# A change to a kernel

A Trainium2 kernel in raw Bass. Each change is traced through the code before it is run; then its result is given, and at the end why.

## The inputs

From the reference program:

~~~python
kernel_name = 'mk_prb_d1_jaxref_r8_00d929'
~~~

The reference program's inputs, by name, type and shape:

~~~text
L0_attn_x: float32 [32, 256, 128]
L0_attn_Wq: float32 [128, 128]
L0_attn_bq: float32 [128]
L0_attn_Wk: float32 [128, 128]
L0_attn_bk: float32 [128]
L0_attn_Wv: float32 [128, 128]
L0_attn_bv: float32 [128]
L0_attn_Wm: float32 [128, 128]
L0_attn_bm: float32 [128]
L0_ffn_w_ln1: float32 [128]
L0_ffn_Wq: float32 [128, 1024]
L0_ffn_Wkva: float32 [128, 48]
L0_ffn_Wkvb: float32 [16, 512]
L0_ffn_Wo: float32 [1024, 128]
L0_ffn_w_ln2: float32 [128]
L0_ffn_Wgate: float32 [128, 8]
L0_ffn_expert_bias: float32 [8]
L0_ffn_Wg: float32 [8, 128, 64]
L0_ffn_Wu: float32 [8, 128, 64]
L0_ffn_Wd: float32 [8, 64, 128]
L0_ffn_sWg: float32 [1, 128, 64]
L0_ffn_sWu: float32 [1, 128, 64]
L0_ffn_sWd: float32 [1, 64, 128]
~~~

## The kernel

This version passes the check below. Parts that the changes do not touch are left out, as marked.

~~~python
from contextlib import ExitStack
import struct
import numpy as np
import concourse.bass as bass
from concourse import mybir
F32 = mybir.dt.float32
F32R = mybir.dt.float32r
BF16 = mybir.dt.bfloat16
ALU = mybir.AluOpType
ACT = mybir.ActivationFunctionType
AX = mybir.AxisListType
H = 16
D = 128
S = 256
EPS = 1e-5
BIG = -1e30
TWO_ONES = struct.unpack("f", struct.pack("I", 0x3F803F80))[0]
WIDE = [(0, 0), (0, 1), (0, 2), (0, 3), (1, 2), (1, 3)]
RUNS = (((0, 0, 2), (2, 0, 1), (3, 0, 1), (4, 1, 2)), ((0, 0, 2), (2, 1, 2), (4, 0, 1), (5, 0, 1)))
UNITS = [(kt, qt, 8 * hh) for hh in range(2) for kt, qt in ((0, 0), (0, 1), (1, 1))]
class Seen:
    def __init__(self, e):
        self.e, self.had = e, {}
    def wait_ge(self, sem, value):
        if self.had.get(id(sem), 0) < value:
            self.had[id(sem)] = value
            self.e.wait_ge(sem, value)
def bc(ap, n):
    return ap.unsqueeze(1).broadcast_to([ap.shape[0], n, ap.shape[1]])
def bl(ap, n):
    return ap.unsqueeze(len(ap.shape)).broadcast_to([*ap.shape, n])
def build(nc, I, out, NB):
    with ExitStack() as ctx:
        def sb(name, shape, dt=F32):
            return ctx.enter_context(nc.sbuf_tensor(name, shape, dt))
        def sem(name):
            return ctx.enter_context(nc.semaphore(name))
        MX = ctx.enter_context(nc.psum_tensor("psm", [128, 2, 512], F32))
        EX = ctx.enter_context(nc.psum_tensor("pse", [128, 2, 512], F32))
        PV = ctx.enter_context(nc.psum_tensor("psv", [128, 512], F32))
        MISC = [ctx.enter_context(nc.psum_tensor(f"ps{i}", [128, 512], F32)) for i in range(3)]
# ... lines 42 to 53 left out
        PT = [PTs[:, i] for i in range(4)]
# ... lines 55 to 76 left out
        pri = sb("pri", [128, 8])
        wgs = sb("wgs", [128, 2, 640], F32R)
        wus = sb("wus", [128, 2, 512], F32R)
        wds = sb("wds", [128, 5, 128])
# ... lines 81 to 91 left out
        OT = [sb(f"OT{i}", [128, 512]) for i in range(2)]
        rden = [sb(f"rden{i}", [128, 16]) for i in range(2)]
        AT = sb("AT", [128, 2, 128])
        BT = sb("BT", [128, 2, 256])
        aT = sb("aT", [128, 768])
        x2T = aT[:, 0:512]
        yy = sb("yy", [128, 4, 128])
        zz = [sb(f"zz{i}", [128, 4, 128]) for i in range(2)]
        x2 = sb("x2", [128, 512], F32R)
        x2lo = sb("x2lo", [128, 512], F32R)
        hT = sb("hT", [128, 5, 512])
# ... lines 103 to 112 left out
        scrA = [nc.dram_tensor(f"scrA{i}", (2, 2, 24, 8, S), BF16).ap() for i in range(2)]
        scrB = [nc.dram_tensor(f"scrB{i}", (2, 96, 8, S), F32).ap() for i in range(2)]
# ... lines 115 to 129 left out
        s_pb0, s_tr, s_pb1, s_pb2, s_kt, s_ks, s_km, s_mk = (sem(n) for n in ("s_pb0", "s_tr", "s_pb1", "s_pb2", "s_kt", "s_ks", "s_km", "s_mk"))
        s_y, s_z, s_sq, s_ms, s_x2, s_xl = (sem(n) for n in ("s_y", "s_z", "s_sq", "s_ms", "s_x2", "s_xl"))
        s_dd, s_ee, s_cm, s_th, s_h = (sem(n) for n in ("s_dd", "s_ee", "s_cm", "s_th", "s_h"))
        s_half, s_k1, s_ksi, s_wa, s_wn, s_wb, s_sa, s_sb = (
            sem(n) for n in ("s_half", "s_k1", "s_ksi", "s_wa", "s_wn", "s_wb", "s_sa", "s_sb"))
        s_bv = sem("s_bv")
        s_v, s_g = sem("s_v"), sem("s_g")
# ... lines 137 to 143 left out
        TH = (0, 1, 3, 4, 2)
        WQK, WIDB, WX, WKK, WN, WMASK, WV = range(1, 8)
        WGU, WSEL, WD, WGW = 3, 4, 5, 6
        use, turns, ends = {}, [0] * 3, [(-99, 0)] * 3
        def claim(w, now, hold, *task):
            i = ends.index(min(ends))
            assert ends[i][0] <= now, task
            ends[i] = now + hold, len(use)
            use[task] = i, turns[i]
            if turns[i]:
                w.wait_ge(s_free[i], turns[i])
            turns[i] += 1
            return MISC[i], s_full[i]
        def arrived(w, *task):
            i, n = use[task]
            w.wait_ge(s_full[i], n + 1)
            return MISC[i], s_free[i]
        def released(w, *task):
            i, n = use[task]
            w.wait_ge(s_free[i], n + 1)
        def unit(br, b, u):
            return 12 * b + 6 * br + u
        def seeds(g):
            return 4 * (g // 12) + 2 * (g % 12 // 3 - 2) + g % 3 // 2 + 1
        block = ctx.enter_context(nc.Block())
        @block.tensor
        def _(e):
            w = Seen(e)
            now = 0
            def mm(o, l, r, start, stop):
                return e.matmul(o, l, r, start=start, stop=stop, skip_group_check=True)
            def mm3(o, l, r, start, stop):
                mm(o, l[0], r[0], start, False)
                mm(o, l[0], r[1], False, False)
                return mm(o, l[1], r[0], False, stop)
            def pair_scores(b, bk, u, K, start):
                s = b % 2
                kt, qt, h0 = UNITS[u]
                keys, queries = slice(128 * kt, 128 * kt + 128), slice(128 * qt, 128 * qt + 128)
                for j in range(4):
                    for i in range(2):
                        rows = slice(64 * i, 64 * i + K)
                        t = mm(bk[:, i, 128 * j:128 * j + 128], ksA[s][rows, h0 // 2 + j, keys], qsA[s][rows, h0 // 2 + j, queries],
                               start and j == 0, True)
                return t
            def mask_one(bk, whole):
                w.wait_ge(s_wa, WMASK)
                for i in range(2):
                    r, o = slice(32 * i, 32 * i + 32), bk[:, i].rearrange("p (h q) -> p h q", h=4)
                    for j in range(4):
                        q = slice(0 if whole else 32 * j, 32 * j + 32)
                        mm(o[32 * j:32 * j + 32, :, q], identb[r, r], bc(later32[r, 128 - (q.stop - q.start):], 4), True, True)
            def max_one(b, u):
                w.wait_ge(d_ar[b % 2], 256 * (b // 2 + 1))
                pair_scores(b, MX, u, 48, UNITS[u][0] != UNITS[u][1]).then_inc(s_mx, 1)
            def max_mask(b, u):
                if b or u:
                    w.wait_ge(s_mr, unit(0, b, u))
                if UNITS[u][0] == UNITS[u][1]:
                    mask_one(MX, False)
            def exp_mask(b, u):
                if b or u:
                    w.wait_ge(s_pt, unit(0, b, u))
                if UNITS[u][0] == UNITS[u][1]:
                    mask_one(EX, True)
            def exp_one(b, u):
                w.wait_ge(d_c[0], 32 * (b + 1))
                pair_scores(b, EX, u, 50, UNITS[u][0] != UNITS[u][1]).then_inc(s_ex, 1)
            def max_two(b, u):
# ... lines 213 to 218 left out
                for i in range(2):
                    o = MX[:, i].rearrange("p (h g q) -> p h g q", h=8, g=2)
                    r = qsB[s][:, 8 * i:8 * i + 8, 64 * q0:64 * q0 + 64].rearrange("p h (g q) -> p h g q", g=2)
                    if kt == q0 // 2:
                        for j in range(2):
                            mm(o[:, :, j, :], ksm[:, 2 * (q0 % 2) + j], r[:, :, j, :], j == 0, False)
                    else:
                        mm(MX[:, i].rearrange("p (h q) -> p h q", h=8), ksm[:, 4], qsB[s][:, 8 * i:8 * i + 8, 64 * q0:64 * q0 + 64], True, False)
            def exp_two(b, u):
                g, s, (kt, qt, h0) = unit(1, b, u), b % 2, UNITS[u]
                w.wait_ge(s_pt, g)
                w.wait_ge(d_c[1], 32 * (b + 1))
                w.wait_ge(d_on, 32)
                for i in range(2):
                    if kt == qt:
                        w.wait_ge(s_sd, 2 * seeds(g) - 1 + i)
                    h = 8 * i + h0 // 2
                    mm(EX[:, i].rearrange("p (h q) -> p h q", h=4), ks1[s][:, 128 * kt:128 * kt + 128],
                       qsB[s][:, h:h + 4, 128 * qt:128 * qt + 128], kt != qt, False)
            def low_products(b, bk, kt, heads, queries):
                s = b % 2
                for i in range(2):
                    r, h = slice(64 * i, 64 * i + 48), slice(8 * i + heads.start, 8 * i + heads.stop)
                    t = mm(bk[:, i].rearrange("p (h q) -> p h q", h=heads.stop - heads.start), ks2[s][r, 128 * kt:128 * kt + 128],
                           qsB[s][r, h, queries], False, True)
                return t
            def max_low(b, u):
                kt, q0 = WIDE[u]
                low_products(b, MX, kt, slice(0, 8), slice(64 * q0, 64 * q0 + 64)).then_inc(s_mx, 1)
            def exp_low(b, u):
                kt, qt, h0 = UNITS[u]
                low_products(b, EX, kt, slice(h0 // 2, h0 // 2 + 4), slice(128 * qt, 128 * qt + 128)).then_inc(s_ex, 1)
            def pv_half(br, b, hh):
# ... lines 252 to 257 left out
                for u in range(3 * hh, 3 * hh + 3):
                    kt, qt, h0 = UNITS[u]
                    for i in range(8):
                        a, j = divmod(i, 4)
                        v = vA[b % 3][:, kt, h0 + i, :] if br == 0 else vB[b % 3][:, kt, :]
                        c = 256 * a + 128 * qt
                        t = mm(PV[32 * j:32 * j + (9, 17)[br], c:c + 128], v,
                               PT[unit(br, b, u) % 4][:, a, 128 * j:128 * j + 128], u == 3 * hh and a == 0, True)
                t.then_inc(s_pv, 1)
            def join_max(br, b):
                bk, f = claim(w, now, 0, "join", br, b)
                w.wait_ge(s_rm, 2 * b + br + 1)
                e.transpose(bk[:, 0:128], R0[br][:].rearrange("p h q -> p (h q)"), ident[:]).then_inc(f, 1)
            def norm(br, b, hh):
                n = 4 * b + 2 * br + hh
                bk, f = claim(w, now, 0, "norm", br, b, hh)
                w.wait_ge(s_ot, n + 1)
                for qt in range(2):
                    for a in range(2):
                        c = 256 * qt + 128 * a
                        t = e.transpose(bk[:, c:c + 128], OT[n % 2][:, 256 * a + 128 * qt:256 * a + 128 * qt + 128], ident[:])
                t.then_inc(f, 1)
            def prep_x(b):
                bk, f = claim(w, now, 0, "x", b)
                w.wait_ge(s_xn, b + 1)
                w.wait_ge(d_w[0], 64)
                for i in range(2):
                    e.transpose(bk[:, 128 * i:128 * i + 128], xn[b % 4][:, i, :], ident[:])
                for i in range(2):
                    t = e.transpose(bk[:, 256 + 128 * i:384 + 128 * i], h1[:, i, :], ident[:])
                t.then_inc(f, 1)
            xnT, h1T = [xs2[:, u, 0:256] for u in range(2)], [xs2[:, u, 256:512] for u in range(2)]
            def prep_qk(b):
                bk, f = claim(w, now, 0, "qk", b)
                released(w, "x", b)
                w.wait_ge(s_wa, WQK)
                mm3(bk[:, 0:256], [wqk[:, u, 0:128] for u in range(2)], xnT, True, True)
                mm3(bk[:, 256:512], [wqk[:, u, 128:256] for u in range(2)], xnT, False, True).then_inc(f, 1)
            def prep_nope(b):
                bk, f = claim(w, now, 0.5, "np", b)
                w.wait_ge(s_wa, WN)
                mm3(bk[:, 0:256], [wqx[:, u, 0:128] for u in range(2)], h1T, True, True)
                mm3(bk[:, 256:512], [wqx[:, u, 128:256] for u in range(2)], h1T, False, True).then_inc(f, 1)
            def prep_v(b):
                bk, f = claim(w, now, 0, "v", b)
                w.wait_ge(s_wa, WV)
                wv = wvA[:].rearrange("p u c -> p (u c)")
                for i in range(2):
                    for x in range(2):
                        t = mm(bk[:, 256 * i:256 * i + 256], xnT[x][:, 128 * i:128 * i + 128], wv, i == 0 and x == 0, x == 1)
                t.then_inc(f, 1)
            def prep_rope(b, a):
                bk, f = claim(w, now, 0, "rope", a, b)
                w.wait_ge(s_wa, WX)
                mm3(bk[:, 0:256], [wqx[:, u, 256 + 128 * a:384 + 128 * a] for u in range(2)], h1T, True, True)
                mm3(bk[:, 256:512], [wqx[:, u, 512 + 128 * a:640 + 128 * a] for u in range(2)], h1T, False, True).then_inc(f, 1)
            def prep_kk(b):
                bk, f = claim(w, now, 0, "kk", b)
                w.wait_ge(s_wa, WKK)
                mm3(bk[0:112, 0:256], [wkk[:, u, 0:112] for u in range(2)], h1T, True, True)
                mm3(bk[0:112, 256:512], [wkk[:, u, 112:224] for u in range(2)], h1T, False, True).then_inc(f, 1)
            def prep_k2(b):
                bk, f = claim(w, now, 0, "k2", b)
                w.wait_ge(s_kt, b + 1)
                for i in range(2):
                    t = e.transpose(bk[:, 16 * i:16 * i + 16], kt_[0:16, 0, 128 * i:128 * i + 128], ident[0:16, 0:16])
                t.then_inc(f, 1)
            def tail_in(b):
                bk, f = claim(w, now, 0, "ta", b)
                released(w, "norm", 1, b, 1)
                for qt in range(2):
                    t = e.transpose(bk[:, 128 * qt:128 * qt + 128], AT[:, qt, :], ident[:])
                t.then_inc(f, 1)
                bk, f = claim(w, now, 0, "tb", b)
                for a in range(2):
                    for qt in range(2):
                        c = 256 * a + 128 * qt
                        t = e.transpose(bk[:, c:c + 128], BT[:, qt, 128 * a:128 * a + 128], ident[:])
                t.then_inc(f, 1)
            def tail_out(b):
                bk, f = claim(w, now, 0, "to", b)
                released(w, "tb", b)
                released(w, "wvt")
                for qt in range(2):
                    mm(bk[:, 128 * qt:128 * qt + 128], aT[:, 128 * qt:128 * qt + 128], wmA[:], qt == 0, True)
                for qt in range(2):
                    mm(bk[:, 256 + 128 * qt:384 + 128 * qt], aT[:, 256 + 128 * qt:384 + 128 * qt], wvo[:, 0], False, False)
                    t = mm(bk[:, 256 + 128 * qt:384 + 128 * qt], aT[:, 512 + 128 * qt:640 + 128 * qt], wvo[:, 1], False, True)
                t.then_inc(f, 1)
            xx = [x2[:], x2lo[:]]
            def moe_x(p):
                bk, f = claim(w, now, 0, "mx", p)
                w.wait_ge(s_x2, p + 1)
                for i in range(4):
                    t = e.transpose(bk[:, 128 * i:128 * i + 128], th[0][:, 128 * i:128 * i + 128], ident[:])
                t.then_inc(f, 1)
            def moe_gate(p):
                bk, f = claim(w, now, 0.5, "gate", p)
                released(w, "mx", p)
                w.wait_ge(s_wb, WGW)
                for i in range(4):
                    t = mm(bk[:, 8 * i:8 * i + 8], x2T[:, 128 * i:128 * i + 128], gw[:], i == 0, True)
                t.then_inc(f, 1)
            def moe_c(p):
                bk, f = claim(w, now, 0, "ct", p)
                w.wait_ge(s_cm, p + 1)
                cc = rt[:, 9:11].rearrange("p a i x -> p (a i x)").rearrange("p (i x) -> p i x", i=4)
                for i in range(4):
                    t = e.transpose(bk[0:16, 128 * i:128 * i + 128], cc[:, i, :], ident[:])
                t.then_inc(f, 1)
            def moe_sel(p, f):
                bk, s = claim(w, now, 0, "sel", f, p)
                released(w, "ct", p)
                w.wait_ge(s_wb, WSEL)
                mm(bk[:], selr[:, f, :], ct2[:], True, True).then_inc(s, 1)
            def moe_g(p, f):
                bk, s = claim(w, now, 0, "g", f, p)
                w.wait_ge(s_wb, WGU)
                w.wait_ge(s_xl, p + 1)
                mm3(bk[:], [wgs[:, u, 128 * f:128 * f + 128] for u in range(2)], xx, True, True).then_inc(s, 1)
            def moe_u(p, f):
                bk, s = claim(w, now, 0, "u", f, p)
                mm3(bk[:], [wus[:, u, 128 * f:128 * f + 128] for u in range(2)], xx, True, True).then_inc(s, 1)
            def moe_d(p, fs):
                if fs[0] == 4:
                    wd[0] = claim(w, now, 2, "wd", p)
                    w.wait_ge(s_wb, WD)
                bk, s = wd[0]
                for f in fs:
                    M = 128 if f < 4 else 64
                    if f < 4:
                        w.wait_ge(s_h, 4 * p + f + 1)
                    else:
                        released(w, "g", 4, p)
                    t = mm(bk[:], wds[0:M, f, :], hT[0:M, f, :], f == 4, f == 3)
                if fs[-1] == 3:
                    t.then_inc(s, 1)
            wd = [None]
            def moe_t(p):
                bk, f = claim(w, now, 0, "mt", p)
                released(w, "wd", p)
                for i in range(4):
                    t = e.transpose(bk[:, 128 * i:128 * i + 128], dT[:, 128 * i:128 * i + 128], ident[:])
                t.then_inc(f, 1)
            def setup_wn():
                bk, f = claim(w, now, 0, "wn")
                w.wait_ge(d_w[1], 96)
                for g in range(4):
                    t = mm(bk[:, 64 * g:64 * g + 64], raw[:, g, :], raw2[:, g, :], g == 0, g == 3)
                t.then_inc(f, 1)
            def setup_wvo():
                bk, f = claim(w, now, 1, "wv")
                w.wait_ge(d_w[2], 64)
                w.wait_ge(d_w[3], 192)
                for g in range(4):
                    t = mm(bk[:, 64 * g:64 * g + 64], raw3[:, g, :], raw2[:, g, :], g == 0, g == 3)
                t.then_inc(f, 1)
            def setup_wvt():
                bk, f = claim(w, now, 1, "wvt")
                released(w, "wv")
                for a in range(2):
                    t = e.transpose(bk[:, 128 * a:128 * a + 128], aT[:, 128 * a:128 * a + 128], ident[:])
                t.then_inc(f, 1)
            def setup_row():
                bk, f = claim(w, now, 1, "row")
                w.wait_ge(s_bv, 1)
                mm(bk[:, 0:128], sq[:, 0:128], wmA[:], True, True).then_inc(f, 1)
            now = -30
            prep_x(0)
            prep_qk(0)
            setup_wn()
            now = -28
            prep_nope(0)
            prep_v(0)
            prep_rope(0, 0)
            now = -26
            prep_rope(0, 1)
            prep_kk(0)
            for c in range(-1, NB + 3):
                n1, n2, q = c + 1, c + 2, c // 2 - 1
                even, odd = c % 2 == 0, c % 2 == 1
                p = q
                before, body, soon, soon3 = 1 <= c <= NB, 0 <= c < NB, c + 2 < NB, c + 3 < NB
                moe, done = 0 <= p < NB // 2, 1 <= p <= NB // 2
                for k in range(12):
                    now = 12 * c + k
                    br, u = divmod(k, 6)
                    if k == 0 and even and done:
                        moe_d(p - 1, (4, 0))
                    if k == 1:
                        if soon:
                            prep_x(n2)
                        if before:
                            pv_half(1, c - 1, 1)
                    if k == 2:
                        if even and done:
                            moe_d(p - 1, (2, 3))
                        if odd and moe:
                            moe_c(p)
                    if k == 3 and odd and moe:
                        moe_g(p, 4)
                    if k == 4 and body:
                        pv_half(0, c, 0)
                    if k == 5 and body:
                        norm(0, c, 0)
                    if k == 6:
                        if soon:
                            prep_rope(n2, 0)
                        if odd and moe:
                            moe_sel(p, 0)
                        if soon:
                            prep_v(n2)
                    if k == 7:
                        if n1 < NB:
                            join_max(0, n1)
                        if soon:
                            prep_kk(n2)
                        if odd and moe:
                            moe_sel(p, 1)
                    if k == 8:
                        if body:
                            norm(0, c, 1)
                        if odd and moe:
                            moe_g(p, 2)
                    if k == 9:
                        if even and moe:
                            moe_g(p, 0)
                        if odd and moe:
                            moe_sel(p, 2)
                    if k == 11 and odd and moe:
# ... lines 488 to 563 left out
        def _(e):
            w = Seen(e)
            own = [0]
            def step(i):
                own[0] += 1
                i.then_inc(s_v, 1)
            def after():
                w.wait_ge(s_v, own[0])
            def stats(b):
                c, o = slice(2 * (b % 6), 2 * (b % 6) + 2), 2 * (b % 4)
                w.wait_ge(d_x[b // 2 % 3], 16 * (b // 6 + 1))
                for i in range(2):
                    step(e.bn_stats(st[:, o + i, :], xs[:, 2 * (b % 6) + i, :]))
                    after()
                    step(e.bn_aggr(mv[:, o + i, :], st[:, o + i, :]))
                after()
                step(e.tensor_copy(sm[:, 6, c], mv[:, o:o + 2, 0]))
                e.tensor_scalar(sm[:, 0, c], mv[:, o:o + 2, 1], EPS, None, ALU.add).then_inc(s_st1, 1)
            def stats2(b):
                c, o = slice(2 * (b % 6), 2 * (b % 6) + 2), 2 * (b % 4)
                w.wait_ge(s_pw1, b + 1)
                step(e.tensor_tensor(sm[:, 2, c], sm[:, 1, c], sm[:, 1, c], ALU.mult))
                after()
                step(e.tensor_tensor(sm[:, 3, c], sm[:, 2, c], mv[:, o:o + 2, 1], ALU.mult))
                after()
                e.tensor_scalar(sm[:, 7, c], sm[:, 3, c], EPS, None, ALU.add).then_inc(s_st2, 1)
            def prep_n(b):
                c = slice(2 * (b % 6), 2 * (b % 6) + 2)
                w.wait_ge(s_pw2, 1)
                step(e.tensor_tensor(sm[:, 5, c], sm[:, 1, c], sm[:, 4, c], ALU.mult))
                after()
                for i in range(2):
                    j = 2 * (b % 6) + i
                    e.tensor_scalar(xn[b % 4][:, i, :], xs[:, j, :], sm[:, 6, j:j + 1], sm[:, 1, j:j + 1], ALU.subtract, ALU.mult)
                    t = e.tensor_scalar(h1[:, i, :], xs[:, j, :], sm[:, 6, j:j + 1], sm[:, 5, j:j + 1], ALU.subtract, ALU.mult)
                t.then_inc(s_xn, 1)
            def prep_xlo(b):
                bk, f = arrived(w, "x", b)
                w.wait_ge(s_xt, b + 1)
                e.tensor_tensor(xs2[:, 1], bk[:], xs2[:, 0].bitcast(F32), ALU.subtract).then_inc(f, 1)
            def prep_a0(b):
                released(w, "qk", b)
                if b >= 1:
                    w.wait_ge(d_aw[(b - 1) % 2], 64 * ((b - 1) // 2 + 1))
                e.tensor_copy(pA[:, 0], fA[:]).then_inc(s_pa0, 1)
            def prep_a1(b):
                w.wait_ge(s_ra, b + 1)
                e.tensor_copy(pA[:, 1], rA[:]).then_inc(s_pa1, 1)
            def prep_blo(b):
                bk, f = arrived(w, "np", b)
                w.wait_ge(s_pb0, b + 1)
                e.tensor_tensor(pB[:, 1, 0], bk[:].rearrange("p (a t) -> p a t", a=2), pB[:, 0, 0].bitcast(F32), ALU.subtract).then_inc(f, 1)
            def prep_rope(b, a):
                bk, f = arrived(w, "rope", a, b)
                bk3 = bk[:].rearrange("p (a t) -> p a t", a=2)
                w.wait_ge(d_w[2], 64)
                w.wait_ge(s_pa2, b + 1)
                if b >= 1:
                    w.wait_ge(s_pb2, b)
                e.tensor_tensor(tc_[:, a], bk3, bc(cs4[:, 0], 2), ALU.mult)
                e.tensor_tensor(ts_[:, a, 1], bk3[:, 0, :], cs4[:, 1, :], ALU.mult)
                e.tensor_tensor(ts_[:, a, 0], bk3[:, 1, :], cs4[:, 2, :], ALU.mult).then_inc(f, 1)
            def prep_v(b):
                bk, f = arrived(w, "v", b)
                if b >= 3:
                    w.wait_ge(s_pv, 4 * (b - 2))
                v = bk[:].rearrange("p (i u h d) -> p i h d u", i=2, u=2, h=H)
                e.tensor_reduce(vA[b % 3][:, :, :, 0:8], v, AX.X, ALU.add).then_inc(f, 1)
            def prep_k2(b):
                bk, f = arrived(w, "k2", b)
                if b >= 3:
                    w.wait_ge(s_pv, 4 * (b - 2))
                e.tensor_copy(vB[b % 3][:, :, 0:16], bk[:, 0:32].rearrange("p (a r) -> p a r", a=2)).then_inc(f, 1)
            def prep_kk(b):
                bk, f = arrived(w, "kk", b)
                w.wait_ge(d_w[2], 64)
                if b >= 1:
                    arrived(w, "k2", b - 1)
                    w.wait_ge(s_ks, b)
                e.tensor_tensor(kt_[:, 0:2], bk[0:112, :].rearrange("p (a t) -> p a t", a=2), kcs[:], ALU.mult).then_inc(f, 1)
            def max_unit(br, b, u):
# ... lines 645 to 652 left out
                if b >= 1:
                    arrived(w, "join", br, b - 1)
                e.tensor_reduce(red, MX[:].rearrange("p i (c q) -> p (i c) q", q=32), AX.X, ALU.max, apply_transpose=True).then_inc(s_mr, 1)
            def join_max(br, b):
                w.wait_ge(s_mr, unit(br, b, 5) + 1)
                if br == 0:
                    w.wait_ge(d_w[2], 64)
                    e.tensor_tensor(R0[0][:, :, 0:4], R0[0][:, :, 0:4], bc(later[:], H), ALU.add)
                    step(e.tensor_tensor(R1[0][:], R1[0][:], bc(later[:], H), ALU.add))
                    after()
                e.tensor_tensor(R0[br][:, :, 4:8], R0[br][:, :, 4:8], R1[br][:], ALU.max).then_inc(s_rm, 1)
            def max_row(br, b):
                bk, f = arrived(w, "join", br, b)
                cc = (cA, cB)[br]
                if b >= 1:
                    w.wait_ge(d_c[br], 32 * b)
                e.tensor_reduce(negm[br][:], bk[:, 0:128].rearrange("p (k q) -> p q k", k=4), AX.X, ALU.max, negate=True).then_inc(f, 1)
                released(w, "join", br, b)
                step(e.tensor_copy(cc[:, 0], negm[br][:]))
# ... lines 672 to 697 left out
            def moe_ms(p):
                w.wait_ge(s_sq, 2 * p + 2)
                e.tensor_scalar(rs[:, 1], rs[:, 0], 1.0 / 128, EPS, ALU.mult, ALU.add).then_inc(s_ms, 1)
# ... lines 701 to 715 left out
            def moe_route2(p):
                after()
                step(e.scalar_tensor_tensor(D2, O1, BIG, DD, ALU.mult, ALU.add))
# ... lines 719 to 731 left out
            def moe_route4(p):
                w.wait_ge(s_ee, p + 1)
                after()
                step(e.tensor_tensor(WW, O2, EE, ALU.mult))
                after()
                step(e.tensor_reduce(rs[:, 7], WW, AX.X, ALU.add))
                after()
                step(e.reciprocal(rs[:, 8], rs[:, 7]))
            def moe_route5(p):
                CC = rt[:, 9:11].rearrange("p a i x -> p (a i x)").rearrange("p (i x) -> p i x", i=4)
                after()
                step(e.tensor_tensor(WW, WW, bl(rs[:, 8], 8), ALU.mult))
                after()
                step(e.tensor_copy(chi[:], WW))
                after()
                e.tensor_copy(CC[:, :, 0:8], chi[:].bitcast(F32))
                e.tensor_tensor(CC[:, :, 8:16], WW, chi[:].bitcast(F32), ALU.subtract).then_inc(s_cm, 1)
            def moe_hg(p, f):
                M = 128 if f < 4 else 64
# ... lines 751 to 760 left out
            def moe_hu(p, f):
                a = th[f % 2][:]
                released(w, "g", f, p)
                bu, fu = arrived(w, "u", f, p)
                e.tensor_tensor(a, a, bu[:], ALU.mult).then_inc(fu, 1)
            def moe_out(p):
                bk, f = arrived(w, "mt", p)
                w.wait_ge(s_z, 2 * p + 2)
                e.tensor_tensor(zz[p % 2][:], bk[:].rearrange("p (i c) -> p i c", i=4), zz[p % 2][:], ALU.add).then_inc(f, 1)
            def split(hi, lo, src):
                step(e.tensor_copy(hi, src))
                after()
                return e.tensor_tensor(lo, src, hi.bitcast(F32), ALU.subtract)
            def setup_qk():
                w.wait_ge(d_w[0], 64)
                split(wqk[:, 0], wqk[:, 1], sqk).then_inc(s_wa, 1)
                e.tensor_copy(identb[:], ident[:]).then_inc(s_wa, 1)
            def setup_stack():
                for i in range(2):
                    t = e.memset(ks1[i][96:128, :].bitcast(F32), 0.0)
                t.then_inc(s_ksi, 1)
                setup_ones(0)
            def setup_ones(i):
                for r in (32, 96):
                    e.memset(ksA[i][r:r + 32].bitcast(F32), TWO_ONES).then_inc(s_k1, 1)
            def setup_a():
                w.wait_ge(d_w[1], 96)
                step(e.tensor_scalar(sx, sx, w1, None, ALU.mult))
                after()
                split(wqx[:, 0, 256:768], wqx[:, 1, 256:768], sx).then_inc(s_wa, 1)
                step(e.tensor_scalar(skk, skk, w1, None, ALU.mult))
                after()
                split(wkk[:, 0], wkk[:, 1], skk).then_inc(s_wa, 1)
# ... lines 794 to 805 left out
            def setup_masks():
                w.wait_ge(d_mk, 32)
                e.tensor_copy(ksm[:, 0:4], zz[0][:])
                e.memset(ksm[:, 4].bitcast(F32), 0.0)
                e.memset(one2[:].bitcast(F32), 1.0)
                e.tensor_copy(same[:], zz[1][0:32, 0:2, :].rearrange("p i c -> p (i c)")).then_inc(s_mk, 1)
            def setup_values():
                for i in range(3):
                    e.memset(vA[i][:, :, :, 8:9], 1.0)
                    e.memset(vB[i][:, :, 16:17], 1.0)
                e.memset(PV[:], 0.0).then_inc(s_sa, 1)
            def setup_experts(i):
                w.wait_ge(d_w[3], 192)
                m, f, c = ((wgs[:, :, 512:640], 1, 128), (wgs[:, :, 0:512], 0, 512), (wus, 2, 512))[i]
                v = PT[f // 2][:, f % 2, 0:c]
                step(e.tensor_scalar(v, v, w2, None, ALU.mult))
                after()
                split(m[:, 0], m[:, 1], v).then_inc(s_wb, 1)
            def setup_rest():
                e.memset(ct2[:].bitcast(F32), 0.0)
                step(e.memset(selr[:].bitcast(F32), 0.0))
                after()
                e.tensor_copy(selr[0:16], selw).then_inc(s_wb, 1)
                e.tensor_scalar(wds[:, 0:4, :], wds[:, 0:4, :], 0.5, None, ALU.mult)
                e.tensor_scalar(wds[0:64, 4, :], wds[0:64, 4, :], 0.5, None, ALU.mult).then_inc(s_wb, 1)
                e.tensor_scalar(gw[:], gw[:], w2, None, ALU.mult).then_inc(s_wb, 1)
            def setup_wvo():
                bk, f = arrived(w, "wv")
                e.tensor_copy(aT[:, 0:256], bk[:, 0:256]).then_inc(f, 1)
            def setup_wvt():
                bk, f = arrived(w, "wvt")
                e.tensor_copy(wvo[:], bk[:, 0:256].rearrange("p (a c) -> p a c", a=2)).then_inc(f, 1)
                e.tensor_copy(sq[:, 0:128], cols[:, 4:5].broadcast_to([128, 128])).then_inc(s_bv, 1)
            def setup_row():
                bk, f = arrived(w, "row")
                e.tensor_tensor(crow[:], bk[:, 0:128], crow[:], ALU.add).then_inc(f, 1)
# ... lines 842 to 906 left out
                        moe_hu(p, 0)
                    if n1 < NB:
                        max_unit(br, n1, u)
                    if c == -1:
                        if k == 0:
                            setup_experts(0)
                        if k == 2:
                            setup_experts(1)
                            setup_wvo()
                        if k == 3:
                            setup_wvt()
                        if k == 5:
                            setup_experts(2)
                            setup_row()
                        if k == 7:
                            setup_rest()
                    if k == 0:
                        if odd and moe:
                            moe_hu(p, 1)
                        if body:
                            join_max(1, c)
                    if k == 1:
                        if before:
                            norm(1, c - 1, 1)
                        if body:
                            max_row(1, c)
                    if k == 2:
                        if soon3:
                            stats(n2 + 1)
                        if soon:
                            prep_a0(n2)
                        if odd and moe:
                            moe_hg(p, 4)
                        if even and done:
                            moe_out(p - 1)
                    if k == 3 and before:
                        tail(c - 1)
                    if k == 5:
                        if n1 < NB:
                            join_max(0, n1)
                        if soon:
                            prep_rope(n2, 0)
                    if k == 6:
                        if n1 < NB:
                            max_row(0, n1)
                        if soon3:
                            stats2(n2 + 1)
                    if k == 7 and soon:
                        prep_rope(n2, 1)
                    if k == 10:
                        if odd and moe:
                            moe_hu(p, 3)
                        if body:
                            norm(1, c, 0)
                    if k == 11 and even and moe:
                        moe_route5(p)
                        moe_hg(p, 1)
        @block.scalar
        def _(e):
            w = Seen(e)
            def prep_x(b):
                bk, f = arrived(w, "x", b)
                if b >= 1:
                    arrived(w, "rope", 1, b - 1)
                    arrived(w, "v", b - 1)
                e.activation(xs2[:, 0], bk[:], ACT.Copy).then_inc(s_xt, 1)
            def prep_qk(b):
                bk, f = arrived(w, "qk", b)
                if b >= 1:
                    w.wait_ge(s_tr, 2 * b)
                e.activation(fA[:, 0, :], bk[:, 0:256], ACT.Identity, bias=cols[:, 0:1])
                e.activation(fA[:, 1, :], bk[:, 256:512], ACT.Identity, bias=cols[:, 1:2]).then_inc(f, 1)
            def prep_nope(b):
                bk, f = arrived(w, "np", b)
                if b >= 1:
                    for a in range(2):
                        w.wait_ge(d_bw[(b - 1) % 2][a], 16 * ((b - 1) // 2 + 1))
                e.activation(pB[:, 0, 0], bk[:].rearrange("p (a t) -> p a t", a=2), ACT.Copy).then_inc(s_pb0, 1)
            def prep_rot(b):
                w.wait_ge(s_tr, 2 * b + 2)
                e.activation(pB[:, 0, 1:3], tc_[:].rearrange("p a x t -> p x a t"), ACT.Copy).then_inc(s_pb1, 1)
            def exp_unit(br, b, u):
                g = unit(br, b, u)
                w.wait_ge(s_ex, g + 1)
                if g >= 4:
                    w.wait_ge(s_pv, (g - 4) // 3 + 1)
                else:
                    w.wait_ge(s_wb, WGU)
                    arrived(w, "wv")
                e.activation(PT[g % 4], EX[:], ACT.Exp, scale=(8.0 ** -0.5, 0.125)[br]).then_inc(s_pt, 1)
                if g % 12 in (5, 7, 8, 10):
                    w.wait_ge(s_pt, g + 1)
                    for i in range(2):
                        e.activation(EX[:, i].rearrange("p (h q) -> p h q", h=4), bc(maskb[:], 4), ACT.Copy).then_inc(s_sd, 1)
            def evict(br, b, hh):
                n = 4 * b + 2 * br + hh
                w.wait_ge(s_pv, n + 1)
                if n >= 2:
                    m = n - 2
                    arrived(w, "norm", m // 2 % 2, m // 4, m % 2)
                else:
                    w.wait_ge(s_wb, WSEL)
                e.activation(OT[n % 2][:], PV[:], ACT.Copy).then_inc(s_ot, 1)
            def tail(b):
                bk, f = arrived(w, "ta", b)
                released(w, "wvt")
                if b >= 1:
                    arrived(w, "to", b - 1)
                if b >= 2:
                    arrived(w, "gate", (b - 2) // 2)
                    w.wait_ge(s_xl, (b - 2) // 2 + 1)
                e.activation(aT[:, 0:256], bk[:, 0:256], ACT.Copy).then_inc(f, 1)
                bk, f = arrived(w, "tb", b)
                e.activation(aT[:, 256:768], bk[:], ACT.Copy).then_inc(f, 1)
            def moe_sq(p, a):
                w.wait_ge(s_y, 2 * p + 2)
                if p >= 1:
                    released(w, "mt", p - 1)
                released(w, "row")
                for i in range(2 * a, 2 * a + 2):
                    t = e.activation(sq[:, 128 * i:128 * i + 128], yy[:, i, :], ACT.Square, accum_out=rs[:, 0, i:i + 1])
                t.then_inc(s_sq, 1)
            def moe_x(p):
                bk, f = arrived(w, "mx", p)
                e.activation(x2T, bk[:], ACT.Copy).then_inc(f, 1)
            def moe_exp(p):
                w.wait_ge(s_dd, p + 1)
                e.activation(rt[:, 2], rt[:, 1], ACT.Exp).then_inc(s_ee, 1)
            def moe_c(p):
                bk, f = arrived(w, "ct", p)
                e.activation(ct2[0:16, :], bk[0:16, :], ACT.Copy).then_inc(f, 1)
            def moe_sel(p, f):
                bk, s = arrived(w, "sel", f, p)
                n = 4 * p + f
                if n >= 2:
                    w.wait_ge(s_h, n - 1)
                e.activation(cbs[f % 2][:], bk[:], ACT.Copy).then_inc(s, 1)
            def moe_th(p, f):
                M = 128 if f < 4 else 64
                bk, s = arrived(w, "g", f, p)
                if f >= 2:
                    if f < 4:
                        w.wait_ge(s_h, 4 * p + f - 1)
                    elif p >= 1:
                        arrived(w, "wd", p - 1)
                a = th[f % 2][:] if f < 4 else hT[0:64, 4, :]
                e.activation(a, bk[0:M, :], ACT.Tanh, scale=0.5).then_inc(s_th, 1)
            def moe_d(p):
                bk, f = arrived(w, "wd", p)
                e.activation(dT[:], bk[:], ACT.Copy).then_inc(f, 1)
            prep_x(0)
            prep_qk(0)
            prep_nope(0)
            prep_rot(0)
            for c in range(-1, NB + 3):
                n1, n2, p = c + 1, c + 2, c // 2 - 1
                even, odd = c % 2 == 0, c % 2 == 1
                before, body, soon, soon3 = 1 <= c <= NB, 0 <= c < NB, c + 2 < NB, c + 3 < NB
                moe, done = 0 <= p < NB // 2, 1 <= p <= NB // 2
                for k in range(12):
                    br, u = divmod(k, 6)
                    if k == 0 and even and done:
                        moe_sel(p - 1, 3)
                    if k == 1 and before:
                        evict(1, c - 1, 1)
                    if k == 2:
                        if even and done:
                            moe_d(p - 1)
                        if odd and moe:
                            moe_c(p)
                    if k == 4:
                        if even and moe:
                            moe_sq(p, 0)
                        if body:
                            evict(0, c, 0)
                    if k == 5 and soon:
                        prep_nope(n2)
                    if k == 6 and even and moe:
                        moe_sq(p, 1)
                    if k == 7:
                        if body:
                            evict(0, c, 1)
                        if odd and moe:
                            moe_sel(p, 1)
                    if k == 9:
                        if soon:
                            prep_rot(n2)
                        if even and moe:
                            moe_exp(p)
                    if k == 10:
                        if odd and moe:
                            moe_sel(p, 2)
                        if even and moe:
                            moe_th(p, 0)
                        if body:
                            evict(1, c, 0)
                    if body:
                        exp_unit(br, c, u)
                    if k == 0 and soon:
                        prep_x(n2)
                    if k == 2:
                        if before:
                            tail(c - 1)
                        if soon:
                            prep_qk(n2)
                        if odd and moe:
                            moe_th(p, 4)
                    if k == 5 and odd and moe:
                        moe_sel(p, 0)
                    if k == 7:
                        if odd and moe:
                            moe_th(p, 2)
                        if even and moe:
                            moe_x(p)
                    if k == 9 and odd and moe:
                        moe_th(p, 3)
                    if k == 10 and even and moe:
                        moe_th(p, 1)
        @block.gpsimd
        def _(e):
            w = Seen(e)
            own = [0]
            def step(i):
                own[0] += 1
                i.then_inc(s_g, 1)
                w.wait_ge(s_g, own[0])
            def stats(b):
                c = slice(2 * (b % 6), 2 * (b % 6) + 2)
                w.wait_ge(s_half, 1)
                w.wait_ge(s_st1, b + 1)
                e.tensor_tensor(sm[:, 1, c], sm[:, 0, c], half[:, 0:2], ALU.pow).then_inc(s_pw1, 1)
            def stats2(b):
                c = slice(2 * (b % 6), 2 * (b % 6) + 2)
                w.wait_ge(s_st2, b + 1)
                t = e.tensor_tensor(sm[:, 4, c], sm[:, 7, c], half[:, 0:2], ALU.pow)
                if b:
                    step(t)
                else:
                    t.then_inc(s_pw2, 1)
            def prep_n(b):
                c = slice(2 * (b % 6), 2 * (b % 6) + 2)
                step(e.tensor_tensor(sm[:, 5, c], sm[:, 1, c], sm[:, 4, c], ALU.mult))
                if b >= 1:
                    arrived(w, "x", b - 1)
                if b >= 4:
                    w.wait_ge(s_y, b - 3)
                for i in range(2):
                    j = 2 * (b % 6) + i
                    e.tensor_scalar(xn[b % 4][:, i, :], xs[:, j, :], sm[:, 6, j:j + 1], sm[:, 1, j:j + 1], ALU.subtract, ALU.mult)
                    t = e.tensor_scalar(h1[:, i, :], xs[:, j, :], sm[:, 6, j:j + 1], sm[:, 5, j:j + 1], ALU.subtract, ALU.mult)
                t.then_inc(s_xn, 1)
            def prep_r0(b):
                w.wait_ge(s_pa0, b + 1)
                if b >= 1:
                    w.wait_ge(s_pa2, b)
                e.tensor_tensor(rA[:], fA[:], pA[:, 0], ALU.subtract).then_inc(s_ra, 1)
            def prep_r1(b):
                w.wait_ge(s_pa1, b + 1)
                e.tensor_tensor(pA[:, 2], rA[:], pA[:, 1], ALU.subtract).then_inc(s_pa2, 1)
            def prep_rope(b, a):
                released(w, "rope", a, b)
                e.tensor_tensor(tc_[:, a], tc_[:, a], ts_[:, a], ALU.add).then_inc(s_tr, 1)
            def prep_rlo(b):
                rot = tc_[:].rearrange("p a x t -> p x a t")
                w.wait_ge(s_pb1, b + 1)
                e.tensor_tensor(pB[:, 1, 1:3], rot, pB[:, 0, 1:3].bitcast(F32), ALU.subtract).then_inc(s_pb2, 1)
            def prep_kt(b):
                released(w, "kk", b)
                e.tensor_tensor(kt_[:, 0], kt_[:, 0], kt_[:, 1], ALU.add).then_inc(s_kt, 1)
            def prep_ks(b):
                s = b % 2
                if b >= 2:
                    w.wait_ge(s_ex, unit(1, b - 2, 5) + 1)
                w.wait_ge(s_ksi, 1)
                w.wait_ge(s_kt, b + 1)
                step(e.tensor_copy(ks1[s][0:112, :], kt_[:, 0]))
                e.tensor_tensor(ks2[s][:], kt_[:, 0], ks1[s][0:112, :].bitcast(F32), ALU.subtract).then_inc(s_ks, 1)
            def prep_km(b, kt):
                w.wait_ge(s_ks, b + 1)
                if kt or b:
                    w.wait_ge(s_mx, unit(1, b, 1) + 1 if kt else unit(1, b - 1, 5) + 1)
                n = (5, 4)[kt]
                step(e.tensor_copy(ksm[0:48, 0:n], bc(ks1[b % 2][0:48, 128 * kt:128 * kt + 128], n)))
                e.tensor_copy(ksm[64:112, 0:n], bc(ks1[b % 2][64:112, 128 * kt:128 * kt + 128], n)).then_inc(s_km, 1)
                w.wait_ge(s_km, 2 * b + kt + 1)
            def tail(b):
                p, o = b // 2, 2 * (b % 2)
                y, z = yy[:, o:o + 2, :], zz[p % 2][:, o:o + 2, :]
                released(w, "to", b)
                w.wait_ge(s_y, b + 1)
                step(e.tensor_tensor(z, z, y, ALU.add))
                released(w, "row")
                e.tensor_tensor(z, z, bc(crow[:], 2), ALU.add).then_inc(s_z, 1)
            def moe_x(p):
                w.wait_ge(s_ms, p + 1)
                step(e.tensor_tensor(rs[:, 2], rs[:, 1], half[:, 0:4], ALU.pow))
                e.tensor_tensor(th[0][:].rearrange("p (i c) -> p i c", i=4), yy[:], bl(rs[:, 2], 128), ALU.mult).then_inc(s_x2, 1)
            def moe_split(p):
                released(w, "mx", p)
                step(e.tensor_copy(x2[:], x2T))
                e.tensor_tensor(x2lo[:], x2T, x2[:].bitcast(F32), ALU.subtract).then_inc(s_xl, 1)
            def moe_h(p, f):
                released(w, "u", f, p)
                released(w, "sel", f, p)
                e.tensor_tensor(hT[:, f, :], th[f % 2][:], cbs[f % 2][:], ALU.mult).then_inc(s_h, 1)
            e.memset(half[:], -0.5).then_inc(s_half, 1)
            w.wait_ge(s_half, 1)
            stats(0)
            stats2(0)
            stats(1)
            stats2(1)
            prep_r0(0)
            prep_r1(0)
            prep_n(1)
            prep_rope(0, 0)
            prep_rope(0, 1)
            prep_rlo(0)
            prep_kt(0)
            for c in range(-1, NB + 3):
                n1, n2, p = c + 1, c + 2, c // 2 - 1
                even, odd = c % 2 == 0, c % 2 == 1
                before, soon, soon3 = 1 <= c <= NB, c + 2 < NB, c + 3 < NB
                moe, done = 0 <= p < NB // 2, 1 <= p <= NB // 2
                for k in range(12):
                    if k == 0 and even and done:
                        moe_h(p - 1, 2)
                    if k == 1 and even and done:
                        moe_h(p - 1, 3)
                    if k == 2 and soon:
                        prep_r0(n2)
                    if k == 3:
                        if soon3:
                            stats(n2 + 1)
                        if n1 < NB:
                            prep_ks(n1)
                    if k == 4 and soon:
                        prep_r1(n2)
                    if k == 5:
                        if n1 < NB:
                            prep_km(n1, 0)
                        if before:
                            tail(c - 1)
                    if k == 6:
                        if even and moe:
                            moe_x(p)
                        if odd and moe:
                            moe_h(p, 0)
                            moe_h(p, 1)
                    if k == 7:
                        if n1 < NB:
                            prep_km(n1, 1)
                        if soon:
                            prep_kt(n2)
                            prep_rope(n2, 0)
                    if k == 8:
                        if even and moe:
                            moe_split(p)
                        if soon3:
                            stats2(n2 + 1)
                    if k == 9:
                        if soon:
                            prep_rope(n2, 1)
                        if soon3:
                            prep_n(n2 + 1)
                    if k == 11 and soon:
                        prep_rlo(n2)
        @block.sync
        def _(e):
            w = Seen(e)
            def load_x(c):
                j = c % 3
                if c >= 3:
                    w.wait_ge(s_z, 2 * c - 4)
                e.dma_start(xs[:, 4 * j:4 * j + 4, :], I["x"][512 * c:512 * c + 512, :].rearrange("(n p) c -> p n c", p=128)).then_inc(d_x[j], 16)
            def stack_a(b):
                s = b % 2
                w.wait_ge(s_pa2, b + 1)
                if b >= 2:
                    w.wait_ge(d_ar[s], 256 * (b // 2))
                for i in range(2):
                    for q in range(2):
                        e.dma_start(scrA[s][q, i].rearrange("(x d) h t -> (d h) x t", x=3), pA[64 * i:64 * i + 64, :, q]).then_inc(d_aw[s], 16)
                w.wait_ge(d_aw[s], 64 * (b // 2 + 1))
                if b >= 2:
                    w.wait_ge(s_ex, unit(0, b - 2, 5) + 1)
                w.wait_ge(s_k1, 2 * s + 2)
                for i in range(2):
                    for q, dst in ((0, qsA[s]), (1, ksA[s])):
                        for r, x, m in RUNS[q]:
                            e.dma_start(dst[64 * i + 8 * r:64 * i + 8 * (r + m)], scrA[s][q, i, 8 * x:8 * (x + m)]).then_inc(d_ar[s], 16)
            def stacks_b(b):
                stack_b(b)
                read_b(b, 0)
                read_b(b, 1)
            def stack_b(b):
                s = b % 2
                w.wait_ge(s_pb2, b + 1)
                if b >= 2:
                    for hh in range(2):
                        w.wait_ge(d_br[s][hh], 48 * (b // 2))
                for a in range(2):
                    e.dma_start(scrB[s][a].rearrange("(x r) h t -> (r h) x t", x=6), pB[:, :, :, a].bitcast(F32).rearrange("p u k t -> p (u k) t")).then_inc(d_bw[s][a], 16)
            def read_b(b, i):
                s = b % 2
                w.wait_ge(d_bw[s][i], 16 * (b // 2 + 1))
                if b >= 2:
                    w.wait_ge(s_ex, unit(1, b - 2, 5) + 1)
                e.dma_start(qsB[s][112:114, 8 * i:8 * i + 8, :].bitcast(F32), bc(same[16:18].bitcast(F32), 8)).then_inc(d_br[s][i], 16)
                for x in range(2):
                    r0 = 64 * (x ^ i)
                    e.dma_start(qsB[s][r0:r0 + 48, 8 * i:8 * i + 8, :].bitcast(F32), scrB[s][i, 48 * x:48 * x + 48]).then_inc(d_br[s][i], 16)
# ... lines 1318 to 1329 left out
            def store(p):
                released(w, "mt", p)
                e.dma_start(out[512 * p:512 * p + 512, :].rearrange("(n p) c -> p n c", p=128), zz[p % 2][:]).then_inc(d_o[p % 2], 16)
            def mask_rows(s):
                w.wait_ge(s_mk, 1)
                e.dma_start(qsB[s][48:64].bitcast(F32), bc(same[0:16].bitcast(F32), H)).then_inc(d_ms[s], 16)
                e.dma_start(qsB[s][114:128].bitcast(F32), bc(same[18:32].bitcast(F32), H)).then_inc(d_ms[s], 16)
# ... lines 1337 to 1381 left out
def layout(inputs):
    f = {k: np.asarray(v) for k, v in inputs.items()}
    A, B = "L0_attn_", "L0_ffn_"
# ... lines 1385 to 1419 left out
    blocks_of_32[:, 96:] = np.tile(upper[0:32, 0:32], (4, 1))
# ... lines 1421 to 1431 left out
def kernel(**inputs):
    import concourse.bacc as _bacc
    from concourse.bass_utils import run_bass_kernel_spmd as _run
    nc = _bacc.Bacc("TRN2", target_bir_lowering=False, num_devices=1)
    arrays, aps = {}, {}
    for name, v in layout(inputs).items():
        arrays[f"in_{name}"] = v
        aps[name] = nc.dram_tensor(f"in_{name}", v.shape, mybir.dt.from_np(v.dtype), kind="ExternalInput").ap()
    n = arrays["in_x"].shape[0]
    o = nc.dram_tensor("out_0", (n, 128), F32, kind="ExternalOutput").ap()
# ... lines 1442 to 1445 left out
~~~

## The check

Each version is built for the chip and then run in the instruction-level simulator with its race detector on. The run must end, and the outputs must be finite and agree with the reference within bounds. A version can fail by a data race, a semaphore race, a deadlock, NaN or inf, wrong values, a read of memory that it has not written, or a refusal by the build. The simulator fills memory that was never written with NaN and refuses most reads of bytes that still belong to an earlier tile. The race detector takes semaphore waits and drains, with what follows from them, as order. Queue order serves between TensorE's matmuls and transposes, except in the row-tile case below; on another engine it does not order a compute instruction's write after an earlier compute instruction's read, whatever the distance. It also counts as data races, when nothing orders them, two engines on one PSUM bank and 32-partition quadrant, reads included; two matmuls from different row tiles of one tiling mode into one bank and quadrant; and two Pool instructions in which different Q7 cores both read or both write the same 16 partitions, the cores being counted from each operand's start partition. A wait on an engine's compute instruction covers its earlier compute instructions. Most reads of SBUF or PSUM bytes last written under another tensor's name are refused, padding included.

## Change 1, to the kernel above

~~~diff
--- before.py
+++ after.py
@@ -373,8 +373,11 @@
             def moe_g(p, f):
                 bk, s = claim(w, now, 0, "g", f, p)
                 w.wait_ge(s_wb, WGU)
+                gs = [wgs[:, u, 128 * f:128 * f + 128] for u in range(2)]
+                mm(bk[:], gs[0], xx[0], True, False)
+                mm(bk[:], gs[1], xx[0], False, False)
                 w.wait_ge(s_xl, p + 1)
-                mm3(bk[:], [wgs[:, u, 128 * f:128 * f + 128] for u in range(2)], xx, True, True).then_inc(s, 1)
+                mm(bk[:], gs[0], xx[1], False, True).then_inc(s, 1)
             def moe_u(p, f):
                 bk, s = claim(w, now, 0, "u", f, p)
                 mm3(bk[:], [wus[:, u, 128 * f:128 * f + 128] for u in range(2)], xx, True, True).then_inc(s, 1)
~~~

### Trace

1. One hunk, in TensorE's `moe_g(p, f)`. `gs` names the same two `wgs` slices that were passed to `mm3`. The first two products, both with moving operand `xx[0]` (`x2`), move ahead of `w.wait_ge(s_xl, p + 1)`. The third, with `xx[1]` (`x2lo`), stays behind it and carries `.then_inc(s, 1)`. Touched: one MISC bank, `wgs`, `x2`, `x2lo`, `s_xl`, `s_full`. No shape, tag or count changes.

2. Arithmetic and flags. `mm3` issued `l0*r0` (start), `l0*r1`, `l1*r0` (stop). The new order is `gs0*x2` (start True), `gs1*x2`, `gs0*x2lo` (stop True). The same three terms are summed into one bank of 512 fp32, and the first still clears the bits. The order of two additions changes, which is a rounding matter only. Operands stay F32R in SBUF and f=4 still slices columns 512:640 of 640. The increment sits on the last matmul; the Trainium skill's TensorE page states that matmuls complete in program order, so a reader of `s_full` sees all three. This part closes.

3. Weights. `wgs` is written by `setup_experts(0)` and `(1)`, each ending in `s_wb`. `WGU` is 3, and that wait still precedes all three matmuls. This closes too.

4. Who writes `x2`? GpSimd's `moe_split(p)`: `released(w, "mx", p)`, then `step(e.tensor_copy(x2[:], x2T))`, which increments `s_g`, then the subtraction into `x2lo` with `.then_inc(s_xl, 1)`. The printed TensorE code never waits on `s_g`. The order from the `x2` write to a matmul was therefore `s_xl >= p + 1`, since a wait on the later GpSimd instruction covers the earlier copy. That wait now comes after two reads of `x2`.

5. First trip: p=0 at c=2. GpSimd runs `moe_split(0)` at k=8; TensorE runs `moe_g(0, 0)` at k=9. The k numbers are only positions in separate programs. Does another wait give the order? `moe_gate(0)` has `released(w, "mx", 0)`, a ScalarE increment after `x2T` was copied. It is an input to the GpSimd copy, not its completion. `moe_x(0)` waits `s_x2`, raised by GpSimd at k=6, before the split. `prep_km` raises `s_km` at k=5 and 7, also earlier.

6. Could an indirect chain cover it? At c=2 with `soon`, GpSimd's `prep_rope(n2, 1)` at k=9 raises `s_tr` after the split; ScalarE's `prep_rot` waits on it at k=9 and then issues `exp_unit`, whose `s_pt` TensorE reads. A TensorE wait on that `s_pt` before `moe_g` would give order, and the tail of the TensorE loop is left out. The last pair settles this: p = NB/2-1 gives c = NB, where `body`, `soon` and `n1 < NB` are all false. No `exp_unit`, `prep_rot`, `prep_rope`, `prep_km` or `prep_n` runs there. After its split at k=8, GpSimd has no printed increment that the other engines could pass on before `moe_g(p, 0)`.

7. Does `claim` help at c=NB? It waits on `s_free[i]`, raised by ScalarE or VectorE for an earlier bank use such as "mx", "gate", "to" or "tb". ScalarE's `moe_x` precedes the split. The gate's reader is in `moe_route1`, left out; the printed routing steps need only logits, `s_ee` and their own `s_v`, not `x2`. ScalarE's printed wait on `s_xl` is in `tail(b)`, at `(b - 2) // 2 + 1`; at c=NB that is b=NB-1, so with even NB the value is NB/2-1 = p, the previous pair's split. It does not cover split p.

8. Middle trips: for f=4, 1, 2, 3 of the same p, `s_xl` has already been awaited by the first `moe_g`, so those reads are ordered. `moe_u` has no wait of its own and follows a `moe_g` whose third matmul stands after the wait. The exposure is the first `moe_g` of each pair.

9. Reverse direction: does the next split overwrite `x2` while old reads run? `moe_split(p+1)` needs `released "mx"`, whose transposes follow the earlier matmuls on TensorE, and a wait covers earlier ones. This holds.

10. Consequences. For p=0 an early read could find `x2` unwritten; for later p it would take the previous pair's rows and give wrong values. Both depend on timing, because the copy may land first. The missing order does not: the GpSimd write of `x2` and the TensorE read have no semaphore between them in the printed lines, whatever the schedule. No wait is unsatisfiable, so no deadlock arises. The forecast is a data race on `x2`, with an unwritten read as the lesser possibility.

Verdict before the run: it fails with a data race (chance of passing: 4 in 100).

### Result

The version failed with a data race.

~~~text
RaceCondition: Single-core race (core 0)
READ(x2) without proper synchronization with prior op WRITE(x2) which is Pool instruction #96, but this READ is only synchronized with Pool instructions through #91.
Prior Instruction I-23036 :  PL TensorCopy wait:S[s_free2]>=22 out=[dt.float32r@x2_set:[[512, 128], [1, 512]]] in=[dt.float32@aT_set:[[768, 128], [1, 512]]]  update:S[s_g]++1
Current Instruction I-1539 :  PE Matmult wait:S[s_free1]>=23 out=[dt.float32@ps1_set:[[512, 128], [1, 512]]] in=[dt.float32r@x2_set:[[512, 128], [1, 512]], dt.float32r@wgs_set:[[1280, 128], [1, 128]]] start_tensor_calc=True stop_tensor_calc=False tile_size=(128, 128) tile_position=(0, 0) 
~~~

## Why change 1 failed

Another version passed the same check. Against the failing version:

~~~diff
--- before.py
+++ after.py
@@ -374,9 +374,10 @@
                 bk, s = claim(w, now, 0, "g", f, p)
                 w.wait_ge(s_wb, WGU)
                 gs = [wgs[:, u, 128 * f:128 * f + 128] for u in range(2)]
+                w.wait_ge(s_xl, 2 * p + 1)
                 mm(bk[:], gs[0], xx[0], True, False)
                 mm(bk[:], gs[1], xx[0], False, False)
-                w.wait_ge(s_xl, p + 1)
+                w.wait_ge(s_xl, 2 * p + 2)
                 mm(bk[:], gs[0], xx[1], False, True).then_inc(s, 1)
             def moe_u(p, f):
                 bk, s = claim(w, now, 0, "u", f, p)
@@ -1017,7 +1018,7 @@
                     arrived(w, "to", b - 1)
                 if b >= 2:
                     arrived(w, "gate", (b - 2) // 2)
-                    w.wait_ge(s_xl, (b - 2) // 2 + 1)
+                    w.wait_ge(s_xl, 2 * ((b - 2) // 2) + 2)
                 e.activation(aT[:, 0:256], bk[:, 0:256], ACT.Copy).then_inc(f, 1)
                 bk, f = arrived(w, "tb", b)
                 e.activation(aT[:, 256:768], bk[:], ACT.Copy).then_inc(f, 1)
@@ -1206,7 +1207,8 @@
                 e.tensor_tensor(th[0][:].rearrange("p (i c) -> p i c", i=4), yy[:], bl(rs[:, 2], 128), ALU.mult).then_inc(s_x2, 1)
             def moe_split(p):
                 released(w, "mx", p)
-                step(e.tensor_copy(x2[:], x2T))
+                e.tensor_copy(x2[:], x2T).then_inc(s_xl, 1)
+                w.wait_ge(s_xl, 2 * p + 1)
                 e.tensor_tensor(x2lo[:], x2T, x2[:].bitcast(F32), ALU.subtract).then_inc(s_xl, 1)
             def moe_h(p, f):
                 released(w, "u", f, p)
~~~

The message names a write and a read of `x2`. GpSimd writes it in `moe_split(p)` with `step(e.tensor_copy(x2[:], x2T))`, whose only increment is `s_g`, waited on in the printed code by GpSimd alone. `s_xl` rises at the following subtraction into `x2lo`.

In the passing kernel `w.wait_ge(s_xl, p + 1)` stood before the whole `mm3`, and a wait on the subtraction covers the earlier copy. The change issues `mm(bk[:], gs[0], xx[0], True, False)` first. That read (`start_tensor_calc=True`, from `x2`) waited only on `s_free1`; TensorE was synchronized through Pool #91, while the copy is #96. The call is likely `moe_g(p, 0)`, the first of its pair; p is not named.

The repair gives the copy its own `s_xl` increment: 2p+1 means `x2` is written, 2p+2 means `x2lo` too. TensorE waits for each before its read. ScalarE's `tail` follows to 2((b-2)//2)+2, since the old value 1 for pair 0 would ask only for the copy, not for the subtraction that also reads `x2T`. This cures the fault.

The deciding rule comes from the check's text and the message. The Trainium skill's architecture overview says engines run in parallel and unsynchronised access to the same memory is a real hazard, so a chip can be harmed too (not run).

The trace in hindsight. Step 4 decided it: the copy signals only `s_g`, and the moved wait was TensorE's link to `x2`. Steps 6 and 7 then excluded other chains at c = NB. Recounted for even NB: p = NB/2-1, and `tail(NB-1)` asks for (NB-3)//2+1 = NB/2-1, one short of p+1.

Step 8 is false in "`moe_u` has no wait of its own": its `claim` can issue `w.wait_ge(s_free[i], turns[i])`; it has no `s_xl` wait.

Step 6 left the chain at c=2 open, since the tail of the TensorE loop is left out; the message shows a missing order but does not name c. Step 7's "gate" reader rested partly on left-out `moe_route1`. The unwritten read of step 10 was not reported; the passing version orders the copy first, so it lacks that fault.

To carry over. When a wait is moved down past some reads because it seems to belong to the last operand, check for each read left above it whether a semaphore wait that still stands before it covers its own writer, by that writer's increment, by a later compute instruction's on the same engine, or through a chain from one of these. If a second increment is then added to that semaphore, recount every other wait on it.
